# A change to a kernel

A Trainium2 kernel in Tile for eight cores. Each change is traced through the code before it is run; then its result is given, and at the end why.

## The inputs

From the reference program:

~~~python
kernel_name = 'mk_sandwich_d1_jaxref_r8_ac9704'
~~~

The reference program's inputs, by name, type and shape, before any split over the cores:

~~~text
L0_attn_x: bfloat16 [16, 512, 128]
L0_attn_Wq: bfloat16 [128, 512]
L0_attn_Wk: bfloat16 [128, 512]
L0_attn_Wv: bfloat16 [128, 512]
L0_attn_Wo: bfloat16 [512, 128]
L0_ffn_w1_w: bfloat16 [512, 128]
L0_ffn_w1_s: bfloat16 [512]
L0_ffn_w2_w: bfloat16 [512, 128]
L0_ffn_w2_s: bfloat16 [512]
L0_ffn_h1_w: bfloat16 [512, 512]
L0_ffn_h1_s: bfloat16 [512]
L0_ffn_h2_w: bfloat16 [512, 512]
L0_ffn_h2_s: bfloat16 [512]
L0_ffn_w3_w: bfloat16 [128, 512]
L0_ffn_w3_s: bfloat16 [128]
~~~

## The kernel

This version passes the check below.

~~~python
import numpy as np
import ml_dtypes
import concourse.bass as bass
import concourse.tile as tile
from concourse import mybir
BF = mybir.dt.bfloat16
F = mybir.dt.float32
AF = mybir.ActivationFunctionType
OP = mybir.AluOpType
GAMMA = 0.99
EPS = 1e-5
ACT_P = (
    (("As", 0), ("Ms", 0), ("A2", 0), ("Ms", 1)),
)
NB = 2
T = 512
def input_shard_spec():
    return {"L0_attn_x": (("core_a", "core_b", "hbm"), None, None)}
def _tables():
    p = np.arange(128)
    j = np.arange(4)
    eps2 = EPS * GAMMA ** (-2.0 * (2 * p[:, None] + 256 * (j // 2)[None, :] + (j % 2)[None, :]))
    ginv = GAMMA ** (-1.0 * (p[:, None] + 128 * j[None, :]))
    gt = np.broadcast_to(GAMMA ** np.arange(T)[None, :], (128, T))
    return np.ascontiguousarray(np.concatenate([eps2, ginv, gt], axis=1).astype(np.float32))
def kernel(tc, ins, outs):
    nc = tc.nc
    out = outs[0]
    x = ins["L0_attn_x"]
    tab_d = nc.inline_tensor(_tables(), name="ktab")
    from contextlib import ExitStack
    with ExitStack() as es:
        cp = es.enter_context(tc.sbuf_pool(name="const", bufs=1))
        wp = es.enter_context(tc.sbuf_pool(name="work", bufs=2))
        pp = es.enter_context(tc.psum_pool(name="pp", bufs=2))
        def sc_pair():
            return pp.tile([128, 1024], F, name="sc")
        def gn_bank(dt=F):
            return pp.tile([128, 512 if dt == F else 1024], dt, name="gn" if dt == F else "gnb", tag="gn", bufs=4)
        xn = cp.tile([128, NB, 2, 2, 128], BF, name="xn")
        tab = cp.tile([128, 8 + T], F, name="tab")
        wqkv = cp.tile([128, 3, 512], BF, name="wqkv")
        Wo = cp.tile([128, 4, 128], BF, name="Wo")
        xv = x.rearrange("b (h p j) d -> p b h j d", h=2, j=2)
        nc.sync.dma_start(out=xn[:, 0], in_=xv[:, 0])
        nc.scalar.dma_start(out=wqkv[:, 0], in_=ins["L0_attn_Wq"][:, :])
        nc.sync.dma_start(out=wqkv[:, 1], in_=ins["L0_attn_Wk"][:, :])
        nc.sync.dma_start(out=wqkv[:, 2], in_=ins["L0_attn_Wv"][:, :])
        nc.sync.dma_start(out=tab[:], in_=tab_d[:])
        nc.sync.dma_start(out=xn[:, 1], in_=xv[:, 1])
        raw = {}
        for n, ko, ki in (("w1", 4, 1), ("w2", 4, 1), ("h1", 4, 4), ("h2", 4, 4), ("w3", 1, 4)):
            w = cp.tile([128, ko, ki * 128], BF, name="raw_" + n)
            nc.sync.dma_start(out=w[:], in_=ins[f"L0_ffn_{n}_w"].rearrange("(k p) i -> p k i", p=128))
            sv = cp.tile([128, ko], BF, name="s_" + n)
            nc.sync.dma_start(out=sv[:], in_=ins[f"L0_ffn_{n}_s"].rearrange("(k p) -> p k", p=128))
            raw[n] = (w, sv, ko, ki)
        nc.sync.dma_start(out=Wo[:], in_=ins["L0_attn_Wo"].rearrange("(g p) d -> p g d", p=128))
        eps2 = tab[:, 0:4]
        ginv = tab[:, 4:8]
        gt = tab[:, 8:8 + T]
        eps1 = cp.tile([128, 4], F, name="eps1")
        nc.vector.memset(eps1[:], EPS)
        mhalf = cp.tile([128, 4], F, name="mhalf")
        nc.vector.memset(mhalf[:], -0.5)
        warm = cp.tile([128, 4], F, name="warm")
        nc.gpsimd.tensor_tensor(warm[:], eps1[:], mhalf[:], op=OP.pow)
        zero = cp.tile([128, 512], BF, name="zero")
        nc.vector.memset(zero[:], 0.0)
        ident = cp.tile([128, 128], BF, name="ident")
        m_le = cp.tile([128, 128], BF, name="m_le")
        m_lt = cp.tile([128, 128], BF, name="m_lt")
        m_bd = cp.tile([128, 128], BF, name="m_bd")
        for m in (ident, m_le, m_lt, m_bd):
            nc.vector.memset(m[:], 1.0)
        tri = dict(pattern=[[1, 128]], fill=0.0, base=0, channel_multiplier=-1)
        bd3 = m_bd[:].rearrange("p (b r) -> p b r", r=32)
        def build_ident():
            nc.gpsimd.affine_select(ident[:], ident[:], compare_op=OP.is_equal, **tri)
            nc.gpsimd.affine_select(m_le[:], m_le[:], compare_op=OP.is_ge, **tri)
        def build_masks():
            nc.gpsimd.affine_select(m_lt[:], m_lt[:], compare_op=OP.is_gt, **tri)
            nc.gpsimd.affine_select(bd3, bd3, pattern=[[-32, 4], [0, 32]], compare_op=OP.is_ge, fill=0.0, base=0, channel_multiplier=1)
            nc.gpsimd.affine_select(bd3, bd3, pattern=[[32, 4], [0, 32]], compare_op=OP.is_ge, fill=0.0, base=31, channel_multiplier=-1)
        wT = {}
        def prep_scale(n, k0, k1):
            w, sv, ko, ki = raw[n]
            for k in range(k0, k1):
                if n == "w2":
                    nc.vector.tensor_scalar(w[:, k], w[:, k], sv[:, k:k + 1], 0.5, op0=OP.mult, op1=OP.mult)
                else:
                    nc.vector.tensor_scalar(w[:, k], w[:, k], sv[:, k:k + 1], None, op0=OP.mult)
        def prep_tr(n, i0, per, eng):
            w, sv, ko, ki = raw[n]
            if n not in wT:
                wT[n] = cp.tile([128, ki, ko * 128], BF, name="T_" + n)
            ps = gn_bank(BF)
            for i in range(i0, i0 + per):
                for k in range(ko):
                    c = ((i - i0) * ko + k) * 128
                    nc.tensor.transpose(ps[:, c:c + 128], w[:, k, i * 128:(i + 1) * 128], ident[:])
            dst = wT[n][:, i0:i0 + per].rearrange("p a b -> p (a b)")
            if eng:
                nc.vector.tensor_copy(dst, ps[:, 0:512])
            else:
                nc.scalar.copy(dst, ps[:, 0:512])
        def all_prep():
            prep_scale("w1", 0, 4)
            prep_scale("w2", 0, 4)
            yield
            prep_tr("w1", 0, 1, 1)
            prep_scale("w3", 0, 1)
            yield
            prep_tr("w2", 0, 1, 0)
            prep_scale("h1", 0, 2)
            yield
            prep_tr("w3", 0, 4, 1)
            prep_scale("h1", 2, 4)
            yield
            for i in range(4):
                prep_tr("h1", i, 1, i % 2)
                prep_scale("h2", i, i + 1)
                yield
            for i in range(4):
                prep_tr("h2", i, 1, i % 2)
                yield
        def rstd_of(mv, eps_ap, name):
            r = wp.tile([128, 2], F, name=name)
            nc.gpsimd.tensor_tensor(r[:], mv[:, :, 1], eps_ap, op=OP.add)
            nc.gpsimd.tensor_tensor(r[:], r[:], mhalf[:, 0:2], op=OP.pow)
            return r
        def stats(src2, name):
            st = wp.tile([128, 2, 6], F, name=name + "_st")
            mv = wp.tile([128, 2, 2], F, name=name + "_mv")
            for j in range(2):
                nc.vector.bn_stats(st[:, j], src2[:, j])
            for j in range(2):
                nc.vector.bn_aggr(mv[:, j], st[:, j])
            return mv
        def normed(dst, src2, mv, r):
            for j in range(2):
                nc.vector.tensor_scalar(dst[:, j], src2[:, j], mv[:, j, 0:1], r[:, j:j + 1], op0=OP.subtract, op1=OP.mult)
        def norm_steps(src2, name, dst_view, gap):
            mv = stats(src2, name)
            r = rstd_of(mv, eps1[:, 0:2], name + "_r")
            for _ in range(gap):
                yield
            xh = wp.tile([128, 2, 128], BF, name=name + "_xh")
            normed(xh, src2, mv, r)
            if gap > 1:
                yield
            ps = gn_bank(BF)
            for j in range(2):
                nc.tensor.transpose(ps[:, j * 128:(j + 1) * 128], xh[:, j], ident[:])
            if gap:
                yield
            nc.vector.tensor_copy(dst_view, ps[:, 0:256].rearrange("d (j p) -> d j p", j=2))
        class Unit:
            def __init__(self, idx, b, h, gp, xT, oT, prev):
                self.b, self.h, self.gp, self.oT, self.prev = b, h, gp, oT, prev
                self.xT = xT[:, 256 * h:256 * h + 256]
                self.acts = ACT_P[idx % len(ACT_P)]
                self.gc = [slice((2 * gp + gl) * 128, (2 * gp + gl + 1) * 128) for gl in range(2)]
            def pT(self):
                out = []
                for w in range(2):
                    ps = gn_bank()
                    for gl in range(2):
                        nc.tensor.matmul(ps[:, gl * 256:(gl + 1) * 256], wqkv[:, w, self.gc[gl]], self.xT, start=True, stop=True, skip_group_check=True)
                    t = wp.tile([128, 512], BF, name="qk"[w] + "T", bufs=4)
                    nc.scalar.copy(t[:], ps[:])
                    out.append(t)
                self.qT, self.kT = out
            def pN(self):
                gb = ginv[:, 2 * self.h:2 * self.h + 2].unsqueeze(2).broadcast_to([128, 2, 256])
                cols = slice(self.gp * 256, self.gp * 256 + 256)
                pv = gn_bank()
                for i in range(2):
                    nc.tensor.matmul(pv[:, i * 256:(i + 1) * 256], self.xT[:, i * 128:(i + 1) * 128], wqkv[:, 2, cols], start=True, stop=True, skip_group_check=True)
                pt = gn_bank(BF)
                for w, src in ((1, self.kT), (0, self.qT)):
                    for gl in range(2):
                        for i in range(2):
                            o, c = w * 512 + i * 256 + gl * 128, (gl * 2 + i) * 128
                            nc.tensor.transpose(pt[:, o:o + 128], src[:, c:c + 128], ident[:])
                self.vn = wp.tile([128, 2, 256], BF, name="vn", bufs=5)
                for i in range(2):
                    nc.scalar.mul(self.vn[:, i], pv[:, i * 256:(i + 1) * 256], ginv[:, 2 * self.h + i:2 * self.h + i + 1])
                qk = wp.tile([128, 2, 2, 256], BF, name="qkn", bufs=5)
                nc.vector.tensor_copy(qk[:].rearrange("p w i d -> p (w i d)"), pt[:])
                self.qn, self.kn = qk[:, 0], qk[:, 1]
                self.kw = wp.tile([128, 2, 256], BF, name="kw", bufs=5)
                nc.gpsimd.tensor_tensor(self.kw[:], self.kn, gb, op=OP.mult)
            def state_mm(self, ps, src, names, i, first):
                for z, (lh, rh) in enumerate(names):
                    L, R = getattr(src, lh), getattr(src, rh)
                    for gl in range(2):
                        c = slice(gl * 128, (gl + 1) * 128)
                        o = (2 * z + gl) * 128
                        nc.tensor.matmul(ps[:, o:o + 128], L[:, i, c], R[:, i, c],
                                         start=(first and z == 0 and gl == 0), stop=True, skip_group_check=True)
            def state_evac(self, dst, ps, nz):
                nc.vector.tensor_tensor(dst, ps[:, 0:nz * 256].rearrange("p (z d) -> p z d", d=128),
                                        m_bd[:].unsqueeze(1).broadcast_to([128, 2 * nz, 128]), op=OP.mult)
            def state_a(self, names, tag):
                nz = len(names)
                ps = gn_bank()
                t = wp.tile([128, 2, 2 * nz, 128], BF, name=tag)
                if self.h == 1:
                    for i in range(2):
                        self.state_mm(ps, self.prev, names, i, i == 0)
                    self.state_evac(t[:, 0], ps, nz)
                return ps, t, names
            def state_b(self, part):
                ps, t, names = part
                self.state_mm(ps, self, names, 0, self.h == 0)
                self.state_evac(t[:, 1], ps, len(names))
                return t
            def scores(self, lT, rT, strict, nm, bufs):
                t = wp.tile([128, 4, 4, 128], BF, name=nm, bufs=bufs)
                for hp in range(2):
                    ps = sc_pair()
                    for s in range(4):
                        for h in (2 * hp, 2 * hp + 1):
                            c = (h % 2) * 512 + s * 128
                            nc.tensor.matmul(ps[:, c:c + 128],
                                             lT[32 * h:32 * h + 32, s * 128:(s + 1) * 128],
                                             rT[32 * h:32 * h + 32, s * 128:(s + 1) * 128],
                                             start=True, stop=True, skip_group_check=True)
                    bv = ps[:].rearrange("p (s t) -> p s t", t=128)
                    tv = t[:, 2 * hp:2 * hp + 2].rearrange("p h s t -> p (h s) t")
                    if (nm, hp) in self.acts:
                        nc.scalar.copy(tv, bv)
                        nc.gpsimd.affine_select(tv, tv, pattern=[[0, 8], [1, 128]],
                                                compare_op=OP.is_gt if strict else OP.is_ge,
                                                fill=0.0, base=0, channel_multiplier=-1)
                    else:
                        nc.vector.tensor_tensor(tv, bv, (m_lt if strict else m_le)[:].unsqueeze(1).broadcast_to([128, 8, 128]), op=OP.mult)
                return t
            def intra(self, bank, lh, mat):
                for s in range(4):
                    gl, il = s // 2, s % 2
                    for h in range(4):
                        c0 = gl * 128 + h * 32
                        nc.tensor.matmul(bank[32 * h:32 * h + 32, s * 128:(s + 1) * 128], lh[:, il, c0:c0 + 32], mat[:, h, s],
                                         start=False, stop=True, skip_group_check=True)
            def inter_slots(self):
                return [(gl, il, slice((2 * gl + il) * 128, (2 * gl + il + 1) * 128)) for il in ((1,) if self.h == 0 else (0, 1)) for gl in range(2)]
            def inter(self, bank, S, R, first):
                for n, (gl, il, c) in enumerate(self.inter_slots()):
                    nc.tensor.matmul(bank[:, c], S[:, il, gl], R[:, c], start=(first and n == 0), stop=True, skip_group_check=True)
            def sA(self):
                self.As = self.scores(self.kT, self.qT, False, "As", 3)
            def sM(self):
                self.Ms = self.scores(self.qT, self.kT, True, "Ms", 2)
            def sA2(self):
                self.A2 = self.scores(self.qT, self.wT, False, "A2", 2)
            def cs_a(self):
                self.pCS = self.state_a((("kn", "kw"), ("qn", "vn")), "CS")
            def cs_b(self):
                t = self.state_b(self.pCS)
                self.Ss, self.Cs = t[:, :, 0:2], t[:, :, 2:4]
            def g_a(self):
                self.pG = self.state_a((("kn", "Yn"),), "Gs")
            def g_b(self):
                self.Gs = self.state_b(self.pG)
            def w_inter(self):
                self.wb = gn_bank()
                self.inter(self.wb, self.Ss, self.qT, True)
            def w_intra(self):
                self.intra(self.wb, self.kw, self.As)
                self.wT = wp.tile([128, 512], BF, name="wT")
                nc.vector.tensor_tensor(self.wT[:].rearrange("p (g t) -> p g t", g=2), self.wb[:].rearrange("p (g t) -> p g t", g=2),
                                        gt[:, self.h * 256:self.h * 256 + 256].unsqueeze(1).broadcast_to([128, 2, 256]), op=OP.mult)
            def sY(self):
                yb = gn_bank()
                for n, (gl, il, c) in enumerate(self.inter_slots()):
                    nc.tensor.matmul(yb[:, (il * 2 + gl) * 128:(il * 2 + gl + 1) * 128], self.kT[:, c], self.Cs[:, il, gl],
                                     start=(n == 0), stop=True, skip_group_check=True)
                for s in range(4):
                    gl, il = s // 2, s % 2
                    for h in range(4):
                        c0 = gl * 128 + h * 32
                        nc.tensor.matmul(yb[:, il * 256 + c0:il * 256 + c0 + 32], self.Ms[:, h, s], self.vn[:, il, c0:c0 + 32],
                                         start=False, stop=True, skip_group_check=True)
                self.Yn = wp.tile([128, 2, 256], BF, name="Yn", bufs=5)
                nc.scalar.mul(self.Yn[:].rearrange("p i d -> p (i d)"), yb[:], -1.0)
            def o_inter(self):
                self.ob = gn_bank()
                self.inter(self.ob, self.Cs, self.wT, True)
                self.inter(self.ob, self.Gs, self.qT, False)
            def o_intra(self):
                self.intra(self.ob, self.Yn, self.As)
                self.intra(self.ob, self.vn, self.A2)
                nc.scalar.copy(self.oT[:, 2 * self.gp:2 * self.gp + 2].rearrange("p g t -> p (g t)"), self.ob[:])
        def post_steps(b, h, oT, send, gap):
            if gap > 1:
                yield
            ps = gn_bank()
            for j in range(2):
                for g in range(4):
                    nc.tensor.matmul(ps[:, j * 128:(j + 1) * 128],
                                     oT[:, g].rearrange("p (t j) -> p j t", j=2)[:, j], Wo[:, g],
                                     start=(g == 0), stop=(g == 3))
            y2 = wp.tile([128, 2, 128], F, name="y2")
            nc.scalar.copy(y2[:].rearrange("p j d -> p (j d)"), ps[:, 0:256])
            yield
            mv = stats(y2, "ln2")
            r = rstd_of(mv, eps2[:, 2 * h:2 * h + 2], "ln2_r")
            for _ in range(gap):
                yield
            yl = wp.tile([128, 2, 128], BF, name="yl")
            normed(yl, y2, mv, r)
            x2 = wp.tile([128, 2, 128], F, name="x2", bufs=3)
            nc.vector.tensor_tensor(x2[:], yl[:], xn[:, b, h], op=OP.add)
            x2T = wp.tile([128, 256], BF, name="x2T")
            yield
            yield from norm_steps(x2, "ln3", x2T[:].rearrange("d (j p) -> d j p", j=2), gap)
            yield
            h0 = wp.tile([128, 4, 256], BF, name="h0")
            flat = lambda ap: ap.rearrange("p a t -> p (a t)")
            for k2 in range(2):
                p1, p2 = gn_bank(), gn_bank()
                for nm, p in (("w1", p1), ("w2", p2)):
                    for kk in range(2):
                        k = 2 * k2 + kk
                        nc.tensor.matmul(p[:, kk * 256:(kk + 1) * 256], wT[nm][:, 0, k * 128:(k + 1) * 128], x2T[:], start=True, stop=True, skip_group_check=True)
                g = wp.tile([128, 512], BF, name="gate")
                nc.scalar.activation(g[:], p1[:], AF.Tanh, scale=0.5)
                sg = wp.tile([128, 512], BF, name="silu")
                nc.vector.scalar_tensor_tensor(sg[:], g[:], 1.0, p1[:], op0=OP.add, op1=OP.mult)
                nc.vector.tensor_tensor(flat(h0[:, 2 * k2:2 * k2 + 2]), p2[:], sg[:], op=OP.mult)
                yield
            cur = h0
            for n in ("h1", "h2"):
                nx = wp.tile([128, 4, 256], BF, name="act_" + n)
                for k2 in range(2):
                    p = gn_bank()
                    for kk in range(2):
                        k = 2 * k2 + kk
                        for i in range(4):
                            nc.tensor.matmul(p[:, kk * 256:(kk + 1) * 256], wT[n][:, i, k * 128:(k + 1) * 128], cur[:, i], start=(i == 0), stop=(i == 3), skip_group_check=True)
                    nc.scalar.activation(flat(nx[:, 2 * k2:2 * k2 + 2]), p[:], AF.Gelu)
                    yield
                cur = nx
            if gap > 1:
                yield
            ps = gn_bank()
            for j in range(2):
                for i in range(4):
                    nc.tensor.matmul(ps[:, j * 128:(j + 1) * 128], cur[:, i, j * 128:(j + 1) * 128], wT["w3"][:, i],
                                     start=(i == 0), stop=(i == 3))
            y2 = wp.tile([128, 2, 128], F, name="y2")
            nc.scalar.copy(y2[:].rearrange("p j d -> p (j d)"), ps[:, 0:256])
            yield
            mv = stats(y2, "ln4")
            r = rstd_of(mv, eps1[:, 0:2], "ln4_r")
            for _ in range(gap):
                yield
            yl = wp.tile([128, 2, 128], BF, name="yl4")
            normed(yl, y2, mv, r)
            final = cp.tile([128, 2, 128], BF, name=f"final{b}{h}")
            nc.vector.tensor_tensor(final[:], yl[:], x2[:], op=OP.add)
            for _ in range(gap):
                yield
            send(2 * b + h, final)
        every = [cp.tile([128, 8, 256], BF, name=f"every{k}") for k in range(4)]
        ov = out.rearrange("(r b) (h p j) d -> p b h r (j d)", b=NB, h=2, j=2)
        def send(k, final):
            cc.remote_dma_broadcast_einops(every[k][:], final[:].rearrange("p j d -> p (j d)"), remote_sem=cc.sems[k], repeat="R p f -> S p R f")
        def store(k):
            cc.wait_inc(cc.sems[k], 16, acquire=[every[k][:]])
            for r in range(0, 8, 4):
                nc.sync.dma_start(out=ov[:, k // 2, k % 2, r:r + 4], in_=every[k][:, r:r + 4])
        xTs = [wp.tile([128, T], BF, name="xT") for _ in range(NB)]
        oTs = [wp.tile([128, 4, 256], BF, name="oT", bufs=4) for _ in range(4)]
        U = []
        for idx in range(8):
            b, h, gp = idx // 4, (idx // 2) % 2, idx % 2
            U.append(Unit(idx, b, h, gp, xTs[b], oTs[2 * b + h], U[idx - 2] if h else None))
        def ln1(b, h, gap):
            return norm_steps(xn[:, b, h], "ln1", xTs[b][:, 256 * h:256 * h + 256].rearrange("d (p j) -> d j p", j=2), gap)
        lanes = []
        def warm_pe(n):
            wm = gn_bank()
            for _ in range(n):
                nc.tensor.matmul(wm[:], zero[:, 0:128], zero[:], start=True, stop=True)
        def point(k=1):
            for _ in range(k):
                for ln in list(lanes):
                    if next(ln, "end") == "end":
                        lanes.remove(ln)
        def ln1_rest():
            for b, h in ((0, 1), (1, 0), (1, 1)):
                yield from ln1(b, h, 2)
                yield
        ET = mybir.EngineType
        with tc.collective(replica_groups=[list(range(8))], shared_outs=[e[:] for e in every], sems=4) as cc:
            rate = [(1, 1, 1, 1, 1, 1)] * 2 + [(0, 1, 0, 1, 0, 1)] * 6
            with tc.manual_schedule(engines={ET.PE, ET.Activation, ET.DVE, ET.Pool}):
                build_ident()
                warm_pe(10)
                for _ in ln1(0, 0, 0):
                    pass
                build_masks()
                lanes.append(ln1_rest())
                U[0].pT()
                U[0].pN()
                point()
                U[1].pT()
                U[0].sA()
                point()
                U[1].pN()
                point()
                U[0].sM()
                point()
                U[0].cs_a()
                U[0].cs_b()
                for n in range(8):
                    if n == 0:
                        lanes.append(all_prep())
                    has1, has2 = n + 1 < 8, n + 2 < 8
                    if has1:
                        U[n + 1].sA()
                    U[n].w_inter()
                    if n > 0:
                        U[n - 1].o_inter()
                    U[n].w_intra()
                    point(rate[n][0])
                    if n > 0:
                        U[n - 1].o_intra()
                    if n in (2, 4, 6):
                        lanes.append(post_steps((n - 2) // 4, (n // 2 - 1) % 2, oTs[n // 2 - 1], send, 2))
                    if has1:
                        U[n + 1].cs_a()
                    if has2:
                        U[n + 2].pT()
                    point(rate[n][1])
                    if has1:
                        U[n + 1].sM()
                    U[n].sY()
                    if has1:
                        U[n + 1].cs_b()
                    point(rate[n][2])
                    U[n].g_a()
                    point(rate[n][3])
                    U[n].sA2()
                    point(rate[n][4])
                    U[n].g_b()
                    if has2:
                        U[n + 2].pN()
                    point(rate[n][5])
                U[7].o_inter()
                U[7].o_intra()
            lanes.append(post_steps(1, 1, oTs[3], send, 1))
            while lanes:
                point()
            for k in range(4):
                store(k)
~~~

## The check

Each version is built for the chip and then run in the instruction-level simulator with its race detector on. The run must end, and the outputs must be finite and agree with the reference within bounds. A version can fail by a data race, a semaphore race, a deadlock, NaN or inf, wrong values, a read of memory that it has not written, or a refusal by the build. The simulator fills memory that was never written with NaN and refuses most reads of bytes that still belong to an earlier tile. Tile gives a tile its slot at its first write; tiles of one tag take their slots in the order in which the code first writes them, while other ready work may be reordered; a deadlock over slots is found when the kernel is built.

## Change 1, to the kernel above

~~~diff
--- before.py
+++ after.py
@@ -302,7 +302,7 @@
                     nc.tensor.matmul(ps[:, j * 128:(j + 1) * 128],
                                      oT[:, g].rearrange("p (t j) -> p j t", j=2)[:, j], Wo[:, g],
                                      start=(g == 0), stop=(g == 3))
-            y2 = wp.tile([128, 2, 128], F, name="y2")
+            y2 = wp.tile([128, 2, 128], F, name="y2", bufs=4)
             nc.scalar.copy(y2[:].rearrange("p j d -> p (j d)"), ps[:, 0:256])
             yield
             mv = stats(y2, "ln2")
@@ -311,13 +311,13 @@
                 yield
             yl = wp.tile([128, 2, 128], BF, name="yl")
             normed(yl, y2, mv, r)
-            x2 = wp.tile([128, 2, 128], F, name="x2", bufs=3)
+            x2 = wp.tile([128, 2, 128], F, name="x2", bufs=4)
             nc.vector.tensor_tensor(x2[:], yl[:], xn[:, b, h], op=OP.add)
-            x2T = wp.tile([128, 256], BF, name="x2T")
+            x2T = wp.tile([128, 256], BF, name="x2T", bufs=4)
             yield
             yield from norm_steps(x2, "ln3", x2T[:].rearrange("d (j p) -> d j p", j=2), gap)
             yield
-            h0 = wp.tile([128, 4, 256], BF, name="h0")
+            h0 = wp.tile([128, 4, 256], BF, name="h0", bufs=4)
             flat = lambda ap: ap.rearrange("p a t -> p (a t)")
             for k2 in range(2):
                 p1, p2 = gn_bank(), gn_bank()
@@ -333,7 +333,7 @@
                 yield
             cur = h0
             for n in ("h1", "h2"):
-                nx = wp.tile([128, 4, 256], BF, name="act_" + n)
+                nx = wp.tile([128, 4, 256], BF, name="act_" + n, bufs=4)
                 for k2 in range(2):
                     p = gn_bank()
                     for kk in range(2):
@@ -350,7 +350,7 @@
                 for i in range(4):
                     nc.tensor.matmul(ps[:, j * 128:(j + 1) * 128], cur[:, i, j * 128:(j + 1) * 128], wT["w3"][:, i],
                                      start=(i == 0), stop=(i == 3))
-            y2 = wp.tile([128, 2, 128], F, name="y2")
+            y2 = wp.tile([128, 2, 128], F, name="y2", bufs=4)
             nc.scalar.copy(y2[:].rearrange("p j d -> p (j d)"), ps[:, 0:256])
             yield
             mv = stats(y2, "ln4")
@@ -396,7 +396,7 @@
                 yield
         ET = mybir.EngineType
         with tc.collective(replica_groups=[list(range(8))], shared_outs=[e[:] for e in every], sems=4) as cc:
-            rate = [(1, 1, 1, 1, 1, 1)] * 2 + [(0, 1, 0, 1, 0, 1)] * 6
+            rate = [(1, 1, 1, 1, 1, 1)] * 2 + [(1, 1, 1, 1, 1, 1)] * 6
             with tc.manual_schedule(engines={ET.PE, ET.Activation, ET.DVE, ET.Pool}):
                 build_ident()
                 warm_pe(10)
@@ -429,7 +429,7 @@
                     point(rate[n][0])
                     if n > 0:
                         U[n - 1].o_intra()
-                    if n in (2, 4, 6):
+                    if False:
                         lanes.append(post_steps((n - 2) // 4, (n // 2 - 1) % 2, oTs[n // 2 - 1], send, 2))
                     if has1:
                         U[n + 1].cs_a()
@@ -452,7 +452,7 @@
                     point(rate[n][5])
                 U[7].o_inter()
                 U[7].o_intra()
-            lanes.append(post_steps(1, 1, oTs[3], send, 1))
+            lanes.extend(post_steps(k // 2, k % 2, oTs[k], send, 1) for k in range(4))
             while lanes:
                 point()
             for k in range(4):
~~~

### Trace

1. The diff in order:
   - First `y2`: pool tag "y2" goes to `bufs=4`, 1024 B per partition per slot.
   - `x2` goes from 3 to 4 slots. `x2T` (512 B) and `h0` (2048 B) go from the default 2 to 4.
   - `act_h1` and `act_h2` go from 2 to 4 slots (2048 B each).
   - Second `y2`: same tag, also 4.
   - `rate` becomes six ones for n = 2..7.
   - `if n in (2, 4, 6)` becomes `if False`, so no post lane is started inside `tc.manual_schedule`.
   - After that block, four `post_steps` lanes with gap 1 enter `lanes` together. They touch tags y2, ln2_*, yl, x2, ln3_*, gate, silu, ln4_*, yl4, PSUM tag "gn", `every[k]` and `cc.sems[k]`.

2. Slots and space. The growth is y2 2 KiB, x2 1 KiB, x2T 1 KiB, h0 4 KiB and the two act tags 8 KiB: 16 KiB per partition. The const pool comes to about 51 KiB: `every` 16, raw weights 11, transposed weights 11, the rest small. Work tags: qT/kT 8, vn/qkn/kw/Yn 25, CS/Gs 6, As/Ms/A2 28, wT/xT 4, oT 8, and post tags about 43 KiB. The sum is near 175 KiB, against the roughly 208 KiB usable per partition that the Trainium skill's SBUF page gives. Both `y2` calls ask for the same count, so the tag is consistent. PSUM is unchanged: "sc" is 2 slots of two banks and "gn" 4 of one, eight banks.

3. Does the new `rate` move work that others read? Points before the n loop: 4. For n = 0 and 1 there are 6 each, as before. `ln1_rest` makes 5 advances per unit: two gap yields, one after `normed`, one after the transposes, then the copy and a yield. Advance 5 (four in the prelude plus `point(rate[0][0])`) emits the copy for (0,1). `U[2].pT()` comes after that point. Advances 10 and 15 emit the copies for (1,0) and (1,1), all by the end of n = 1. `U[4].pT()` is at n = 2. These counts match the old ones.

4. `all_prep` has 4 + 4 + 4 = 12 yields. It is appended at n = 0 and receives 12 points in n = 0 and 1, so its last transpose is emitted there. The first point of n = 2 only ends it. Every `wT` the post lanes read is therefore written earlier, and the later ones in `rate` call an empty list.

5. Inside the manual block only post work was removed. Could that leave an allocation stuck? The held "gn" tiles include `pCS`, `pG`, `wb` and `ob`, whose evacuations stay in the same relative order. Without post tiles fewer banks are live at each write, so the in-order streams have fewer waits. The `oT` tag has `bufs=4` and exactly four tiles, so holding all four until the tail needs no reuse.

6. The generator expression: `lanes.extend(post_steps(k // 2, k % 2, oTs[k], send, 1) for k in range(4))` evaluates each call while `extend` consumes it, so the arguments are bound as k = 0, 1, 2, 3. No late binding of `k` occurs. `ob` copies for all four `oT` tiles are emitted first, `U[7].o_intra()` being last.

7. Four lanes now advance in lockstep. First trip: each lane takes a "gn" bank, multiplies into it and copies to y2. Four banks, four y2 slots. Second trip: `stats(y2, "ln2")` and `rstd_of` run, then a yield with mv and r live. Tags ln2_mv and ln2_r have 2 slots. Lane 2's `bn_aggr` needs lane 0's mv back, and the reader that frees it, `normed(yl, y2, mv, r)` of lane 0, is written a trip later. Is that a cycle?

8. The tail is outside `tc.manual_schedule`, so ready work may be reordered. Lane 0's `normed` needs its own y2, mv and r, and a yl slot (the first of two). None depends on lane 2 or 3. It can be placed ahead of lane 2's blocked write; yl is then freed by the `x2` add, with four x2 slots. The same applies to lane 1 freeing for lane 3. Closed, on the condition that the scheduler defers blocked work there.

9. Does the tag "gn" join lanes into a cycle? Its order is out-projection 0..3, transposes 0..3, then p1,p2 pairs by lane for k2 = 0, then k2 = 1, and so on. Lane 2's transposes need ln3_mv from lane 0, freed by lane 0's ln3 `normed`, which needs no bank. Lane 2's ln3_xh slot is freed by lane 0's transposes, which stand earlier in "gn" order. Lane 0's p1 waits behind lane 3's transposes, whose needs lead back to lanes 0, 1 and 2, not to lane 0's p1.

10. Middle trip: lane 0 takes p1,p2, lane 1 the other two banks, lane 2 waits. Lane 0's tanh, `scalar_tensor_tensor` and multiply read both banks in the same trip and free gate, silu and the banks. h0 stays live through both trips and the h1 matmuls, with four slots for four lanes. cur and nx for h1 and h2 likewise have one slot per lane.

11. Last trips: the second y2 of lane 0 reuses lane 0's first, whose readers `stats` and `normed` for ln2 are long done; the others follow in order. ln4_mv and ln4_r repeat step 8, with yl4 freed by the add into `final`, a const tile. x2 stays live to that add: four slots for four lanes, where three would have held lane 3's x2 back behind lane 0's last add, itself behind lane 3 in "gn" order.

12. The sends: k = 0..3, each with its own `every[k]` and `cc.sems[k]`, one increment stream per semaphore. `store(k)` waits with `acquire=[every[k][:]]` as before. No wait was attached only to the removed branch. The internals of the collective call are not printed.

13. Values: the arithmetic, masks, `eps2` columns `2*h` and operand memories are unchanged; Pool still reads only SBUF in `rstd_of`. The riskiest access is lane 2's write of a two-slot tile such as ln2_mv; lane 0's `normed`, free to move forward outside the manual block, closes it. The long-lived tags got four slots each. The forecast is a pass, with a slot deadlock as the main remaining doubt.

Verdict before the run: it passes the check (chance of passing: 85 in 100).

### Result

The version passed the check.

## Why change 1 passed

A near version deadlocked:

~~~text
concourse.bass_interp.DeadlockException: Deadlock detected!
Tile x2_2036 (needed by I-2037, InstTensorTensor from kernel.py::315) is waiting for a slot of tag 'x2' (without tag= or offset=, a tile's tag is its name) of pool 'work' (bufs=3); all of that tag's slots are held by x2_2009, x2_2024, x2_2030.
If the tiles on a line above must be live at the same time, raise bufs= for their tag or give some of them another tag.
Core 0, ins I-2065, InstBNStats from kernel.py::136 deadlocked waiting for instruction I-2037, InstTensorTensor from kernel.py::315 to complete in instruction I-2065
[cut]
~~~

From that version to this one (the hunks that bear on the fault; 3 others are left out):

~~~diff
--- before.py
+++ after.py
@@ -312,11 +312,11 @@
             yl = wp.tile([128, 2, 128], BF, name="yl")
             normed(yl, y2, mv, r)
-            x2 = wp.tile([128, 2, 128], F, name="x2", bufs=3)
+            x2 = wp.tile([128, 2, 128], F, name="x2", bufs=4)
             nc.vector.tensor_tensor(x2[:], yl[:], xn[:, b, h], op=OP.add)
-            x2T = wp.tile([128, 256], BF, name="x2T")
+            x2T = wp.tile([128, 256], BF, name="x2T", bufs=4)
             yield
             yield from norm_steps(x2, "ln3", x2T[:].rearrange("d (j p) -> d j p", j=2), gap)
             yield
-            h0 = wp.tile([128, 4, 256], BF, name="h0")
+            h0 = wp.tile([128, 4, 256], BF, name="h0", bufs=4)
             flat = lambda ap: ap.rearrange("p a t -> p (a t)")
             for k2 in range(2):
@@ -397,5 +397,5 @@
         ET = mybir.EngineType
         with tc.collective(replica_groups=[list(range(8))], shared_outs=[e[:] for e in every], sems=4) as cc:
-            rate = [(1, 1, 1, 1, 1, 1)] * 2 + [(0, 0, 0, 0, 0, 0)] * 6
+            rate = [(1, 1, 1, 1, 1, 1)] * 2 + [(1, 1, 1, 1, 1, 1)] * 6
             with tc.manual_schedule(engines={ET.PE, ET.Activation, ET.DVE, ET.Pool}):
                 build_ident()
@@ -430,5 +430,5 @@
                     if n > 0:
                         U[n - 1].o_intra()
-                    if n in (2, 4, 6):
+                    if False:
                         lanes.append(post_steps((n - 2) // 4, (n // 2 - 1) % 2, oTs[n // 2 - 1], send, 2))
                     if has1:
@@ -453,5 +453,5 @@
                 U[7].o_inter()
                 U[7].o_intra()
-            lanes.append(post_steps(1, 1, oTs[3], send, 1))
+            lanes.extend(post_steps(k // 2, k % 2, oTs[k], send, 1) for k in range(4))
             while lanes:
                 point()
~~~

The change brings all four `post_steps` lanes together in the tail. `x2` is written before ln3, read by ln3 and read last at `final`, so four are live at once. `x2 = wp.tile([128, 2, 128], F, name="x2", bufs=4)` gives each lane a slot.

The near version had three. Its zero `rate` froze the lanes appended at n = 2, 4 and 6, so they reached the tail unadvanced beside the last lane. Its message says x2_2036 waits while x2_2009, x2_2024 and x2_2030 hold all three slots.

The gap-1 lane skips the first yield, so x2_2009 is likely its tile. To reach `final` it needs "gn" banks for h1, which the code writes after the transposes of the lane still lacking an `x2`. Those transposes cannot run, and the `p1` banks of the other two holders come later still, so no slot comes back. That chain is read from the code; the printed part of the message names no instruction but the `x2` add and a BNStats waiting for it.

The rule is the task's: slots go at first write, and one tag's tiles are first written in code order. `y2`, `x2T`, `h0` and `act_*` also have four slots here; which of them was needed is not run.

In the first kernel, the three earlier lanes advanced inside the block, which staggered their `x2` lifetimes.

On a chip. No chip run of this version is shown, and a pass in the simulator leaves that open.

The trace in hindsight. The forecast was right. Step 11 decided it: three `x2` slots would hold lane 3 back behind lane 0's last add, "itself behind lane 3 in "gn" order". The near version's message shows that tag exhausted. Recounted and correct: 16 KiB of growth, 12 yields of `all_prep`, 5 advances per `ln1_rest` unit, 4 points before the loop. Step 13 ranks ln2_mv as the riskiest write, but the tag that stuck in the near run was `x2`, which that step covers only among "the long-lived tags". Step 8 rested on the scheduler deferring blocked work outside the manual block; the pass settles that doubt for the two-slot tags here. Step 12 rested on collective internals not printed.

To carry over. When a change makes several generator lanes run in lockstep, count for each tag the tiles live from first write to last read, and check whether the last reader's PSUM bank stands in tag order behind a lane that still lacks a slot.
